# A change to a kernel

A Trainium2 kernel in raw Bass. Each change is traced through the code before it is run; then its result is given, and at the end why.

## The inputs

The reference program's inputs, by name, type and shape:

~~~text
x: float32 [8, 1024, 64]
adj: float32 [1024, 1024]
L0_gnn_H: float32 [1024, 64]
L0_gnn_W: float32 [64, 64]
L0_gnn_W_ind: float32 [64, 64]
L0_gnn_a_node: float32 [64]
L0_gnn_a_gn: float32 [64]
L0_gnn_a_ge: float32 [64]
L0_gnn_fcW: float32 [64, 128]
L0_gnn_fcb: float32 [128]
L0_gnn_av: float32 [128]
L1_gnn_node_embeddings: float32 [1024, 16]
L1_gnn_Wq: float32 [64, 64]
L1_gnn_bq: float32 [64]
L1_gnn_Wk: float32 [64, 64]
L1_gnn_bk: float32 [64]
L1_gnn_Wv: float32 [64, 64]
L2_gnn_embedding: float32 [1024, 16]
L2_gnn_weight: float32 [16, 3, 64, 64]
L2_gnn_bias: float32 [16, 64]
L3_gnn_net_params: float32 [8192]
~~~

## The kernel

This version passes the check below. Parts that the changes do not touch are left out, as marked.

~~~python
from contextlib import ExitStack
import concourse.bass as bass
from concourse import mybir
F32 = mybir.dt.float32
F32R = mybir.dt.float32r
BF16 = mybir.dt.bfloat16
I32 = mybir.dt.int32
ALU = mybir.AluOpType
ACT = mybir.ActivationFunctionType
AX = mybir.AxisListType
P = 128
B = 8
N = 1024
F = 64
E = 64
NT = N // P
BP = B // 2
BF = B * F
HALF = N // 2
D = 16
CHUNKS = 3
ROUND = CHUNKS * P
ROUNDS = -(-P * E // ROUND)
NEG = -1e9
BIG = 3e38
OUT = -1e30
EPS = 1e-5
C_ID = 0
C_ID2 = C_ID + P
C_ONE = C_ID2 + P
C_BEFORE = C_ONE + P
C_TRI = C_BEFORE + P
C_STEP = C_TRI + NT + 1
C_IOTA = C_STEP + ROUNDS + 1
C_PJ = C_IOTA + ROUND
C_M1 = C_PJ + CHUNKS * (ROUNDS + 1)
C_NEGH = C_M1 + 1
CW = C_NEGH + 2 * NT
W_H = 0
# ... lines 40 to 46 stand in the diff
W_GE = W_AV + 1
W_Q = W_GE + F
W_K = W_Q + P
W_V = W_K + P
W_BQ = W_V + P
W_BK = W_BQ + 1
W_EMB = W_BK + 1
W_L3 = W_EMB + NT * D
WW = W_L3 + 2 * P
def program(nc, x_nat, x_tr, adj_tr, h_nat, h_tr, consts, weights, w01, w2, emb_bias, out):
    ctx = ExitStack()
    with ctx:
        def sb(name, shape, dt=F32):
            return ctx.enter_context(nc.sbuf_tensor(name, shape, dt))
        stage_sems = []
        def sem(name):
            stage_sems.append(nc.alloc_semaphore(name))
            return stage_sems[-1]
# ... lines 65 to 68 left out
        PS = ctx.enter_context(nc.psum_tensor("PS", [P, 8, 512], F32))
        ADJH = sb("ADJH", [P, NT, N], F32R)
        ADJL = sb("ADJL", [P, NT, N], F32R)
        CN = sb("CN", [P, CW])
        WT = sb("WT", [P, WW])
        SLOT = NT * BF
        SLOTS_IN_ARENA = 7
        arena_at = -(-nc.sbuf_base // 32) * 32
        arena = sb("arena", [P, SLOTS_IN_ARENA * SLOT])
        def rounded(name, column, shape):
            n = 1
            for k in shape[1:]:
                n *= k
            assert column + n <= SLOTS_IN_ARENA * SLOT
            return nc.alloc_sbuf_tensor_at(name, shape, F32R, offset=arena_at + 4 * column)
# ... lines 84 to 87 left out
        ident = CN[:, C_ID:C_ID + P]
        ones = CN[:, C_ONE:C_ONE + P]
        def bits(ap):
            return ap.bitcast(F32)
        def wt(at, n, rows=P):
            return WT[0:rows, at:at + n]
        def tile(t):
            return slice(t * P, (t + 1) * P)
        def groups(ap):
            return ap.rearrange("p (b f) -> p b f", f=F)
        def spread(ap, n=F):
            return ap.unsqueeze(2).broadcast_to([ap.shape[0], ap.shape[1], n])
# ... lines 100 to 107 left out
        def link(dve, ins):
            ln_count[0] += 1
            ins.then_inc(ln_step, 1)
            dve.wait_ge(ln_step, ln_count[0])
# ... lines 112 to 115 left out
        def norm_scales(dve, n, at=0, sign=0.5):
# ... lines 117 to 125 left out
            dve.tensor_scalar(v, v, 1.0 / F, EPS, ALU.mult, ALU.add).then_inc(ln_var, 1)
        ln_var = ctx.enter_context(nc.semaphore("ln_var"))
        ln_rstd = ctx.enter_context(nc.semaphore("ln_rstd"))
        def norm_rstd(pool, n, at, nth):
            pool.wait_ge(ln_var, nth)
            pool.tensor_tensor(LN_Y[:, at:at + n], LN_V[:, at:at + n], CN[:, C_NEGH:C_NEGH + n], ALU.pow).then_inc(ln_rstd, 1)
# ... lines 132 to 139 left out
        def adjacent(pe, rest, t, acc, high, low, parts=None):
            for m in range(NT):
                if parts:
                    pe.wait_ge(parts[0], parts[2] + m + 1)
                pe.matmul(acc, ADJH[:, m, tile(t)], high(m), start=(m == 0), stop=False, skip_group_check=True)
            with pe.If(rest > 0):
                for m in range(NT):
                    pe.matmul(acc, ADJL[:, m, tile(t)], high(m), start=False, stop=False, skip_group_check=True)
            for m in range(NT):
                if parts:
                    pe.wait_ge(parts[1], parts[2] + m + 1)
                ins = pe.matmul(acc, ADJH[:, m, tile(t)], low(m), start=False, stop=(m == NT - 1), skip_group_check=True)
            return ins
        XN = node_major(5)
        XT = feature_major(0)
        HP = node_major(2)
        XWH = rounded("XWH", 5 * SLOT, [P, NT, BF])
        XWL = rounded("XWL", 6 * SLOT, [P, NT, BF])
        IND = node_major(3)
        RAW = arena[:, 3 * SLOT:4 * SLOT].rearrange("p (r n) -> p r n", n=N)
# ... lines 160 to 172 stand in the diff
                    for i in range(2))
        hN = arena[:, 4 * SLOT + 3 * N:4 * SLOT + 3 * N + NT * E].rearrange("p (t e) -> p t e", e=E)
        limN = arena[:, 4 * SLOT + 3 * N + NT * E:5 * SLOT].rearrange("p (t e) -> p t e", e=E)
        degH = sb("degH", [P, NT])
        none = sb("none", [P, NT])
        degE = sb("degE", [P, NT])
        degS = sb("degS", [P, NT])
        LO = sb("LO", [P, NT])
        HI = sb("HI", [P, NT])
        kst = sb("kst", [NT, ROUNDS])
        kq = sb("kq", [NT, 1])
        first_i = sb("first_i", [1, NT + 1], I32)
        nmx = sb("nmx", [P, BP])
# ... lines 186 to 191 stand in the diff
                            for i in range(4))
        HET = arena[:, edges_at + 4 * edge_cols:edges_at + 5 * edge_cols].rearrange("p (a c) -> p a c", c=P)
        THE = arena[:, edges_at + 5 * edge_cols:edges_at + 7 * edge_cols].rearrange("p (a c) -> p a c", c=P)
        ae = sb("ae", [P, BP])
        SM = sb("SM", [P, 17])
        AGBD = sb("AGBD", [P, B, F])
        DG = arena[:, SLOT:SLOT + B * E].rearrange("p (b e) -> p b e", e=E)
# ... lines 199 to 205 stand in the diff
            sem(s) for s in ("consts_in", "early_in", "weights_in", "x_in", "hT_in", "hN_in", "one_ready"))
        xT_in = [sem(f"xT_in{q}") for q in range(BP)]
        adj_in = [sem(f"adj_in{i}") for i in range(4)]
        adjh_ready, adjl_ready, rest_seen, rest_ready, xwh_ready = (
# ... lines 210 to 219 stand in the diff
        heT_ready, heT_out, fce_ready, the_done, se_ready, sm_ready, seB_ready, seB_out = (
            sem(s) for s in ("heT_ready", "heT_out", "fce_ready", "the_done", "se_ready", "sm_ready", "seB_ready", "seB_out"))
        zero_set, dstep, degT_ready, kq_ready, first_ready, sl = (
            sem(s) for s in ("zero_set", "dstep", "degT_ready", "kq_ready", "first_ready", "sl"))
# ... lines 224 to 231 stand in the diff
                for q in range(BP):
                    sp.dma_start(XT[:, q, :], x_tr[q * P:(q + 1) * P, :]).then_inc(xT_in[q], 16)
                sp.dma_start(hN, h_nat.rearrange("(t p) e -> p t e", p=P)).then_inc(hN_in, 16)
                for t in range(NT):
                    if t >= 4:
                        sp.wait_ge(adjl_ready, t - 3)
                    sp.dma_start(RAW[:, t % 4, :], adj_tr[t * P:(t + 1) * P, :]).then_inc(adj_in[t % 4], 16)
            @block.gpsimd
            def _(pool):
                pool.memset(SM[:, :], 0.0).then_inc(sl, 1)
                pool.memset(AGBD[:, :, :], 0.0).then_inc(zero_set, 1)
                pool.memset(HM[:, :, :], 0.0).then_inc(zero_set, 1)
                pool.memset(zero16[:, :], 0.0).then_inc(zero_set, 1)
                pool.wait_ge(sl, 1)
                pool.memset(SM[0:64, 16:17], 1.0).then_inc(zero_set, 1)
                for t in range(NT):
                    pool.wait_ge(adj_in[t % 4], 16 * (t // 4 + 1))
                    pool.wait_ge(adjh_ready, t + 1)
                    pool.tensor_tensor(ADJL[:, t, :], RAW[:, t % 4, :], bits(ADJH[:, t, :]), ALU.subtract).then_inc(adjl_ready, 1)
            @block.scalar
            def _(act):
                act.dma_start(WT[:, 0:W_EARLY], weights[:, 0:W_EARLY]).then_inc(early_in, 16)
                act.dma_start(maskT, h_tr).then_inc(hT_in, 16)
                act.dma_start(CN[:, :], consts).then_inc(consts_in, 16)
                act.dma_start(WT[:, W_EARLY:WW], weights[:, W_EARLY:WW]).then_inc(weights_in, 16)
                def split_adj(t):
                    act.wait_ge(adj_in[t % 4], 16 * (t // 4 + 1))
                    act.activation(ADJH[:, t, :], RAW[:, t % 4, :], ACT.Copy).then_inc(adjh_ready, 1)
                def h_copy(t):
                    act.wait_ge(h_ready, t + 1)
                    act.activation(HP[:, t, :], PS[:, 2 + t % 2, :], ACT.Copy, bias=1.0).then_inc(h_out, 1)
                def likely_nodes(q):
                    act.wait_ge(ex_max, q + 1)
# ... lines 265 to 318 stand in the diff
                split_adj(7)
# ... lines 320 to 336 stand in the diff
            def _(dve):
                def link(ins):
                    dn[0] += 1
                    ins.then_inc(dstep, 1)
                    dve.wait_ge(dstep, dn[0])
                def rest_seen_in(t):
                    dve.wait_ge(adjl_ready, t + 1)
                    dve.tensor_reduce(rest_max[:, t:t + 1], bits(ADJL[:, t, :]), AX.X, ALU.max,
# ... lines 345 to 412 stand in the diff
                xw_low(1)
# ... lines 414 to 442 stand in the diff
                    ins = dve.tensor_copy(SM[r, B + par:2 * B:2], PS[r, 5, 0:BP])
# ... lines 444 to 506 stand in the diff
                def xw_tile(t):
# ... lines 508 to 576 stand in the diff
                    ins = pe.matmul(PS[:, 5, q:q + 1], THE[:, q, :], wt(W_AV, 1), start=True, stop=True)
# ... lines 578 to 584 stand in the diff
        HPH = rounded("HPH", 0, [P, NT, BF])
        HPL = rounded("HPL", 2 * SLOT, [P, NT, BF])
        S1 = arena[:, 6 * SLOT:6 * SLOT + CHUNKS * BF].rearrange("p (c k) -> p c k", k=BF)
        AGS = rounded("AGS", 6 * SLOT + CHUNKS * BF, [P, BF])
        AGM1 = rounded("AGM1", 6 * SLOT + CHUNKS * BF + BF, [P, BF])
        SELF = rounded("SELF", 6 * SLOT + CHUNKS * BF + 2 * BF, [P, CHUNKS, P])
        SELG = rounded("SELG", 6 * SLOT + CHUNKS * BF + 2 * BF + ROUND, [P, CHUNKS, P])
        NSG = rounded("NSG", 6 * SLOT + CHUNKS * BF + 2 * BF + 2 * ROUND, [P, CHUNKS, P])
        S0 = arena[:, 4 * SLOT:4 * SLOT + CHUNKS * BF].rearrange("p (c k) -> p c k", k=BF)
        NSF = arena[:, 4 * SLOT + CHUNKS * BF:4 * SLOT + CHUNKS * BF + ROUND].rearrange("p (c n) -> p c n", n=P)
        EST = arena[:, 4 * SLOT + CHUNKS * BF + ROUND:4 * SLOT + CHUNKS * BF + 2 * ROUND].rearrange("p (c n) -> p c n", n=P)
        NST = arena[:, 4 * SLOT + 3 * N + BF:4 * SLOT + 3 * N + BF + ROUND].rearrange("p (c n) -> p c n", n=P)
# ... lines 597 to 607 left out
        fold_ready, agh_ready, agl_ready, agn_ready, hph_ready, hpl_ready = (
            sem(s) for s in ("fold_ready", "agh_ready", "agl_ready", "agn_ready", "hph_ready", "hpl_ready"))
        ns_half, ns_ready, r_ready, nt_ready, nst_out, est_ready, sT_ready, self_ready, nsg_ready, selg_ready, small_ready = (
            sem(s) for s in ("ns_half", "ns_ready", "r_ready", "nt_ready", "nst_out", "est_ready", "sT_ready", "self_ready",
                             "nsg_ready", "selg_ready", "small_ready"))
        ts_ready, lg_ready, thh_ready, xc_ready, be_ready, cc_ready, gath_ready, m_ready, z_ready, e_ready, t_ready, w_ready = (
            sem(s) for s in ("ts_ready", "lg_ready", "thh_ready", "xc_ready", "be_ready", "cc_ready", "gath_ready", "m_ready",
                             "z_ready", "e_ready", "t_ready", "w_ready"))
        acc_done, acc_out, rn_ready, g_done = (sem(s) for s in ("acc_done", "acc_out", "rn_ready", "g_done"))
# ... lines 617 to 626 left out
        with nc.Block() as block:
# ... lines 628 to 633 left out
            def _(pe):
# ... lines 635 to 676 left out
                pe.nop().then_inc(acc_done, 1)
                for t in range(NT):
# ... lines 679 to 683 left out
                    with pe.Fori(first[t], first[t + 1]) as j:
# ... lines 685 to 707 left out
                        for c in range(CHUNKS):
                            ins = pe.matmul(PS[:, 7, ZN_AT:ZN_AT + B], NST[:, c, :], CC[:, c, :], start=False, stop=True,
                                            skip_group_check=True)
                        ins.then_inc(acc_done, 1)
            @block.vector
            def _(dve):
# ... lines 714 to 732 left out
                dve.tensor_tensor(AGS[64:128, :], PS[64:128, 7, :], bits(AGS[64:128, :]), ALU.subtract).then_inc(agl_ready, 1)
# ... lines 734 to 739 left out
                for t in range(NT):
                    with dve.Fori(first[t], first[t + 1]) as j:
                        k_next, t_next = next_round(j, t, first)
                        at = t_next * (ROUNDS + 1) + k_next
                        def mix(c, nth):
                            dve.wait_ge(gath_ready, CHUNKS * j + nth)
                            dve.tensor_tensor(groups(S0[:, c, :]), groups(PS[:, bank_of[c], :]), spread(BE[:, c, :]),
                                              ALU.mult).then_inc(m_ready, 1)
                        def shift(c, nth):
                            dve.wait_ge(m_ready, CHUNKS * j + nth)
# ... lines 750 to 963 left out
                def turn(q):
                    if q >= 1:
                        pe.wait_ge(gT_o, q)
                    for t in range(NT):
                        ins = pe.transpose(PS[:, t // 4, (t % 4) * P:(t % 4 + 1) * P], GN[:, t, tile(q)], ident)
                    ins.then_inc(gT_r, 1)
                    if q >= 1:
                        pe.wait_ge(iT_o, q)
                    for t in range(NT):
                        ins = pe.transpose(PS[:, 2 + t // 4, (t % 4) * P:(t % 4 + 1) * P], IND[:, t, tile(q)], ident)
                    ins.then_inc(iT_r, 1)
# ... lines 975 to 1011 left out
        NMX, ZZ, RZ = SMALLS
# ... lines 1013 to 1329 left out
        with nc.Block() as block:
# ... lines 1331 to 1579 left out
            def _(pe):
# ... lines 1581 to 1607 left out
                def turn(t):
                    at = turn_banks.start
                    banks_free(unit(t, 0) - 2 if t else 0)
                    pe.wait_ge(xx_ready, 2 * t + 2)
                    for b in range(B):
                        ins = pe.transpose(PS[:, at + b // 4, tile(b % 4)], XX[:, b, :, :].rearrange("p k f -> p (k f)"), ident)
                    ins.then_inc(kT_ready, 1)
# ... lines 1615 to 1653 left out
                def spread_nodes(u, nodes, halves=range(2)):
# ... lines 1655 to 1657 left out
                    for half in halves:
# ... lines 1659 to 1663 left out
                        if last:
                            with pe.If(rest > 0):
                                for m in range(NT):
                                    pe.matmul(acc[:, half, :], NH[:, m, tile(q)], ADJL[:, m, c], start=False, stop=False,
                                              skip_group_check=True)
                        for m in nodes:
                            if u == 0 and half == 0:
                                pe.wait_ge(n_l, m + 1)
                            ins = pe.matmul(acc[:, half, :], NL[:, m, tile(q)], ADJH[:, m, c], start=False, stop=(m == NT - 1),
                                            skip_group_check=True)
# ... lines 1674 to 1716 left out
def kernel(**inputs):
# ... lines 1718 to 1723 left out
    consts[:, C_ID2:C_ID2 + P] = np.tile(np.eye(F), (2, 2))
# ... lines 1725 to 1729 left out
    consts[:, C_PJ:C_M1] = np.arange(1, ROUND * (ROUNDS + 1) + 1).reshape(CHUNKS * (ROUNDS + 1), P).T
# ... lines 1731 to 1733 left out
    def diagonal(at, w):
        n = w.shape[1]
        weights[0:64, at:at + n] = w
        weights[64:128, at + n:at + 2 * n] = w
    def twice(at, w):
        weights[0:64, at:at + w.shape[1]] = w
        weights[64:128, at:at + w.shape[1]] = w
    diagonal(W_H, a["L0_gnn_W"])
# ... lines 1742 to 1750 stand in the diff
    weights[:, W_AV] = a["L0_gnn_av"]
    weights[:, W_GE:W_GE + F] = a["L0_gnn_a_ge"][None, :]
    diagonal(W_Q, a["L1_gnn_Wq"])
    diagonal(W_K, a["L1_gnn_Wk"])
    diagonal(W_V, a["L1_gnn_Wv"])
    twice(W_BQ, a["L1_gnn_bq"][:, None])
    twice(W_BK, a["L1_gnn_bk"][:, None])
    weights[:, W_EMB:W_EMB + NT * D] = a["L2_gnn_embedding"].reshape(NT, P, D).transpose(1, 0, 2).reshape(P, NT * D)
    l3 = a["L3_gnn_net_params"].reshape(2, F, F)
    diagonal(W_L3, l3[0])
    diagonal(W_L3 + P, l3[1])
# ... lines 1762 to 1780 left out
~~~

## The check

Each version is built for the chip and then run in the instruction-level simulator with its race detector on. The run must end, and the outputs must be finite and agree with the reference within bounds. A version can fail by a data race, a semaphore race, a deadlock, NaN or inf, wrong values, a read of memory that it has not written, or a refusal by the build. The simulator fills memory that was never written with NaN and refuses most reads of bytes that still belong to an earlier tile. The race detector takes semaphore waits and drains, with what follows from them, as order. Queue order serves between TensorE's matmuls and transposes, except in the row-tile case below; on another engine it does not order a compute instruction's write after an earlier compute instruction's read, whatever the distance. It also counts as data races, when nothing orders them, two engines on one PSUM bank and 32-partition quadrant, reads included; two matmuls from different row tiles of one tiling mode into one bank and quadrant; and two Pool instructions in which different Q7 cores both read or both write the same 16 partitions, the cores being counted from each operand's start partition. A wait on an engine's compute instruction covers its earlier compute instructions. Most reads of SBUF or PSUM bytes last written under another tensor's name are refused, padding included.

## Change 1, to the kernel above

~~~diff
--- before.py
+++ after.py
@@ -40,7 +40,7 @@
 W_IND = W_H + P
 W_HT = W_IND + P
 W_A16 = W_HT + P
-W_EARLY = W_A16 + 2 * B * BP
+W_EARLY = W_A16 + F * BP
 W_FC = W_EARLY
 W_FCB = W_FC + 2 * P
 W_AV = W_FCB + 1
@@ -160,13 +160,12 @@
         EX = feature_major(1)
         ET = arena[:, 6 * SLOT:7 * SLOT].rearrange("p (t q c) -> p t q c", t=NT, q=BP)
         ROWS = 2 * B
-        SC = arena[0:ROWS, 5 * SLOT:5 * SLOT + N]
-        LK = arena[0:ROWS, 5 * SLOT + N:5 * SLOT + 2 * N]
-        PICK = arena[0:ROWS, 5 * SLOT + 2 * N:5 * SLOT + 2 * N + BF]
-        maskT = arena[0:E, 4 * SLOT:4 * SLOT + N]
-        OUTB = nc.alloc_sbuf_tensor_at("OUTB", [E, N], BF16, offset=arena_at + 4 * (4 * SLOT + N))
-        IDB = nc.alloc_sbuf_tensor_at("IDB", [E, P], BF16, offset=arena_at + 4 * (4 * SLOT + N + HALF))
-        WS = arena[:, 4 * SLOT + N + HALF + F:4 * SLOT + N + HALF + F + BP * ROWS].rearrange("p (q c) -> p q c", c=ROWS)
+        SC = arena[0:F, 5 * SLOT:5 * SLOT + N]
+        LK = arena[0:F, 5 * SLOT + N:5 * SLOT + 2 * N]
+        maskT = arena[64:128, 4 * SLOT:4 * SLOT + N]
+        TERMS = rounded("TERMS", 4 * SLOT + N, [P, N])
+        PICK = rounded("PICK", 5 * SLOT + 2 * N, [P, BF])
+        WS = arena[:, 5 * SLOT + 2 * N + BF:5 * SLOT + 2 * N + BF + BP * F].rearrange("p (q c) -> p q c", c=F)
         eff = arena[:, 4 * SLOT + 2 * N:4 * SLOT + 2 * N + NT * E]
         P1 = arena[:, 4 * SLOT + 2 * N + NT * E:4 * SLOT + 3 * N].rearrange("p (t e) -> p t e", e=E)
         LOT, HIT = (arena[:, 4 * SLOT + 3 * N + i * NT * (ROUNDS + 1):4 * SLOT + 3 * N + (i + 1) * NT * (ROUNDS + 1)]
@@ -186,6 +185,7 @@
         Zs = sb("Zs", [P, BP])
         rZ = sb("rZ", [P, BP])
         rdg = sb("rdg", [P, NT])
+        DIAG = arena[:, SLOT:SLOT + N].rearrange("p (t c) -> p t c", c=P)
         HM = sb("HM", [P, NT, 17])
         edges_at, edge_cols = SLOT + SLOT // 2, BP * F
         AG, AGM, AEX, HE = (arena[:, edges_at + i * edge_cols:edges_at + (i + 1) * edge_cols].rearrange("p (q f) -> p q f", f=F)
@@ -199,7 +199,7 @@
         SEB = arena[:, SLOT + B * E:SLOT + 2 * B * E].rearrange("p (b e) -> p b e", e=E)
         LGM = arena[:, SLOT + 2 * B * E:SLOT + 4 * B * E].rearrange("p (a b e) -> p a b e", a=2, e=E)
         zero16 = sb("zero16", [P, 512], BF16)
-        ONR = sb("ONR", [P, 2], F32R)
+        ONR = rounded("ONR", 4 * SLOT + 2 * N, [P, P])
         rest_max = sb("rest_max", [P, NT + 1])
         has_rest = sb("has_rest", [1, 1], I32)
         consts_in, early_in, weights_in, x_in, hT_in, hN_in, one_ready = (
@@ -210,10 +210,11 @@
             sem(s) for s in ("adjh_ready", "adjl_ready", "rest_seen", "rest_ready", "xwh_ready"))
         h_ready, h_out, xw_ready, xw_out = sem("h_ready"), sem("h_out"), sem("xw_ready"), sem("xw_out")
         pick_ready, mask_ready, ws_ready, ws_out = sem("pick_ready"), sem("mask_ready"), sem("ws_ready"), sem("ws_out")
-        sc_ready, sc_out, lk_out, lg_in, ex_max, ex_done = (
-            sem(s) for s in ("sc_ready", "sc_out", "lk_out", "lg_in", "ex_max", "ex_done"))
+        sc_ready, sc_out, lk_out, high_out, low_out, lg_in, ex_max, ex_done = (
+            sem(s) for s in ("sc_ready", "sc_out", "lk_out", "high_out", "low_out", "lg_in", "ex_max", "ex_done"))
         hg_ready, hg_out = sem("hg_ready"), sem("hg_out")
-        ind_ready, ind_scale, ind_out = sem("ind_ready"), sem("ind_scale"), sem("ind_out")
+        ind_ready, deg_ready, diag_ready, rdg_ready, ind_out = (
+            sem(s) for s in ("ind_ready", "deg_ready", "diag_ready", "rdg_ready", "ind_out"))
         et_ready, et_outA, et_outD = sem("et_ready"), sem("et_outA"), sem("et_outD")
         rz_ready, agg_ready, agg_out, aex_done, he_ready = (
             sem(s) for s in ("rz_ready", "agg_ready", "agg_out", "aex_done", "he_ready"))
@@ -224,8 +225,13 @@
         dn = [0]
         def logit_banks(q):
             return PS[:, 4 + 2 * (q % 2):6 + 2 * (q % 2), :]
+        TURNS = (0, 2, 1, 3)
         def turn_bank(q):
-            return 2 * (q % 2)
+            return (0, 0, 4, 6)[q]
+        def xw_bank(t):
+            return 4 + t % 4
+        def ind_bank(t):
+            return (t + 2) % 4
         with nc.Block() as block:
             @block.sync
             def _(sp):
@@ -265,54 +271,61 @@
                     act.activation(EX[:, q, :], logit_banks(q).rearrange("p a n -> p (a n)"), ACT.Exp, bias=nmx[:, q:q + 1],
                                    accum_out=Zs[:, q:q + 1]).then_inc(ex_done, 1)
                 def turned_copy(q):
-                    act.wait_ge(et_ready, q + 1)
+                    act.wait_ge(et_ready, TURNS.index(q) + 1)
                     act.activation(ET[:, 0:4, q, :], PS[:, turn_bank(q), :].rearrange("p (t c) -> p t c", c=P),
                                    ACT.Copy).then_inc(et_outA, 1)
                 def xw_high(t):
                     act.wait_ge(xw_ready, t + 1)
-                    act.activation(XWH[:, t, :], PS[:, t % 4, :], ACT.Copy).then_inc(xwh_ready, 1)
-                for half in range(2):
+                    act.activation(XWH[:, t, :], PS[:, xw_bank(t), :], ACT.Copy).then_inc(xwh_ready, 1)
+                def scores_copy(half):
                     act.wait_ge(sc_ready, half + 1)
-                    act.activation(SC[:, half * HALF:(half + 1) * HALF], PS[0:ROWS, half, :], ACT.Copy).then_inc(sc_out, 1)
+                    act.activation(SC[:, half * HALF:(half + 1) * HALF], PS[0:F, half, :], ACT.Copy).then_inc(sc_out, 1)
+                def scores_high(half):
+                    s = slice(half * HALF, (half + 1) * HALF)
+                    act.wait_ge(lk_out, half + 1)
+                    act.activation(TERMS[0:F, s], LK[:, s], ACT.Copy).then_inc(high_out, 1)
+                scores_copy(0)
+                scores_copy(1)
+                scores_high(0)
                 h_copy(0)
+                scores_high(1)
                 h_copy(1)
                 act.wait_ge(hg_ready, 1)
                 act.wait_ge(zero_set, 2)
                 act.activation(HM[:, :, 0:B], PS[:, 0, 0:NT * ROWS].rearrange("p (t c) -> p t c", c=ROWS)[:, :, B:ROWS],
                                ACT.Copy, scale=0.5).then_inc(hg_out, 1)
+                h_copy(2)
                 likely_nodes(0)
-                h_copy(2)
                 likely_nodes(1)
                 h_copy(3)
-                split_adj(0)
                 likely_nodes(2)
                 turned_copy(0)
                 h_copy(4)
+                likely_nodes(3)
+                split_adj(0)
                 h_copy(5)
+                turned_copy(2)
+                turned_copy(1)
+                h_copy(6)
                 split_adj(1)
-                h_copy(6)
+                turned_copy(3)
                 h_copy(7)
-                split_adj(2)
-                likely_nodes(3)
-                turned_copy(1)
-                turned_copy(2)
-                split_adj(3)
-                turned_copy(3)
-                for t in range(4, 7):
+                for t in range(2, 7):
                     split_adj(t)
                 def industry_out(t):
-                    act.wait_ge(ind_scale, t + 1)
-                    act.activation(IND[:, t, :], PS[:, 2 + t % 2, :], ACT.Copy, bias=1.0,
+                    act.wait_ge(rdg_ready, 1)
+                    act.wait_ge(ind_ready, t + 1)
+                    act.activation(IND[:, t, :], PS[:, ind_bank(t), :], ACT.Copy, bias=1.0,
                                    scale=rdg[:, t:t + 1]).then_inc(ind_out, 1)
+                xw_high(0)
                 act.wait_ge(agg_ready, 1)
                 act.wait_ge(rz_ready, 1)
                 for q in range(BP):
                     for par in range(2):
                         r = slice(64 * par, 64 * par + 64)
-                        ins = act.activation(AG[r, q, :], PS[r, 4, q * P + 64 * par:q * P + 64 * par + 64],
+                        ins = act.activation(AG[r, q, :], PS[r, 2, q * P + 64 * par:q * P + 64 * par + 64],
                                              ACT.Copy, scale=rZ[r, q:q + 1])
                 ins.then_inc(agg_out, 1)
-                xw_high(0)
                 xw_high(1)
                 act.wait_ge(agg_out, 1)
                 act.activation(AEX[:, :, :], AG[:, :, :], ACT.Exp, bias=CN[:, C_M1:C_M1 + 1]).then_inc(aex_done, 1)
@@ -320,17 +333,17 @@
                 for t in range(2, NT):
                     xw_high(t)
                 act.wait_ge(heT_ready, 1)
-                act.activation(HET[:, :, :], PS[:, 5, 0:2 * P].rearrange("p (a c) -> p a c", c=P),
+                act.activation(HET[:, :, :], PS[:, 6, 0:2 * P].rearrange("p (a c) -> p a c", c=P),
                                ACT.Copy).then_inc(heT_out, 1)
                 industry_out(0)
                 act.wait_ge(fce_ready, 1)
                 act.wait_ge(weights_in, 16)
                 for par in range(2):
-                    act.activation(THE[:, par:BP:2, :], PS[:, 6 + par, 0:2 * P].rearrange("p (a c) -> p a c", c=P), ACT.Tanh,
+                    act.activation(THE[:, par:BP:2, :], PS[:, 6 + par, 2 * P:4 * P].rearrange("p (a c) -> p a c", c=P), ACT.Tanh,
                                    bias=wt(W_FCB, 1)).then_inc(the_done, 1)
                 industry_out(1)
                 act.wait_ge(seB_ready, 1)
-                act.activation(SEB[:, :, :], PS[:, 5, :].rearrange("p (b e) -> p b e", e=E), ACT.Copy).then_inc(seB_out, 1)
+                act.activation(SEB[:, :, :], PS[:, 4, :].rearrange("p (b e) -> p b e", e=E), ACT.Copy).then_inc(seB_out, 1)
                 for t in range(2, NT):
                     industry_out(t)
             @block.vector
@@ -345,68 +358,44 @@
                                       apply_absolute_value=True).then_inc(rest_seen, 1)
                 def xw_low(t):
                     dve.wait_ge(xwh_ready, t + 1)
-                    dve.tensor_tensor(XWL[:, t, :], PS[:, t % 4, :], bits(XWH[:, t, :]), ALU.subtract).then_inc(xw_out, 1)
+                    dve.tensor_tensor(XWL[:, t, :], PS[:, xw_bank(t), :], bits(XWH[:, t, :]), ALU.subtract).then_inc(xw_out, 1)
                 def largest(q):
                     dve.wait_ge(lg_in, q + 1)
                     dve.tensor_reduce(nmx[:, q:q + 1], logit_banks(q).rearrange("p a n -> p (a n)"), AX.X, ALU.max,
                                       negate=True).then_inc(ex_max, 1)
                 def turned_copy(q):
-                    dve.wait_ge(et_ready, q + 1)
+                    dve.wait_ge(et_ready, TURNS.index(q) + 1)
                     dve.tensor_copy(ET[:, 4:8, q, :], PS[:, turn_bank(q) + 1, :].rearrange("p (t c) -> p t c", c=P)).then_inc(et_outD, 1)
                 dve.wait_ge(ws_ready, 1)
-                dve.tensor_copy(WS, PS[:, 7, 0:BP * ROWS].rearrange("p (q c) -> p q c", c=ROWS)).then_inc(ws_out, 1)
+                dve.tensor_copy(WS, PS[:, 7, 0:BP * F].rearrange("p (q c) -> p q c", c=F)).then_inc(ws_out, 1)
+                dve.wait_ge(consts_in, 16)
+                link(dve.tensor_copy(PICK[0:F, :].rearrange("p (b e) -> p b e", e=E), spread(CN[0:F, C_ID:C_ID + B], E)))
+                dve.tensor_copy(PICK[32:48, :].rearrange("p (b e) -> p b e", e=E), spread(CN[32:48, C_ID + 32:C_ID + 32 + B], E)).then_inc(pick_ready, 1)
+                dve.tensor_copy(PICK[64:128, :].rearrange("p (q c) -> p q c", c=P),
+                                CN[64:128, C_ID2:C_ID2 + P].unsqueeze(1).broadcast_to([F, BP, P])).then_inc(pick_ready, 1)
                 dve.wait_ge(hT_in, 16)
-                dve.tensor_scalar(OUTB[:, :], maskT, 0.0, OUT, ALU.is_le, ALU.mult).then_inc(mask_ready, 1)
-                dve.wait_ge(consts_in, 16)
-                dve.tensor_copy(IDB[:, :], CN[0:E, C_ID2:C_ID2 + P]).then_inc(mask_ready, 1)
-                dve.tensor_copy(PICK.rearrange("p (b e) -> p b e", e=E), spread(CN[0:ROWS, C_ID:C_ID + B], E)).then_inc(pick_ready, 1)
+                dve.tensor_scalar(TERMS[64:128, :], maskT, 0.0, OUT, ALU.is_le, ALU.mult).then_inc(mask_ready, 1)
                 for half in range(2):
                     s = slice(half * HALF, (half + 1) * HALF)
                     dve.wait_ge(sc_out, half + 1)
-                    dve.scalar_tensor_tensor(LK[:, s], PS[0:ROWS, half, :], 0.2, SC[:, s], ALU.mult, ALU.max).then_inc(lk_out, 1)
+                    dve.scalar_tensor_tensor(LK[:, s], PS[0:F, half, :], 0.2, SC[:, s], ALU.mult, ALU.max).then_inc(lk_out, 1)
+                for half in range(2):
+                    s = slice(half * HALF, (half + 1) * HALF)
+                    dve.wait_ge(high_out, half + 1)
+                    dve.tensor_tensor(TERMS[32:48, s], LK[32:48, s], bits(TERMS[32:48, s]), ALU.subtract).then_inc(low_out, 1)
                 largest(0)
                 largest(1)
-                dve.wait_ge(hN_in, 16)
-                link(dve.tensor_scalar(hN, hN, 0.0, None, ALU.is_gt))
-                dve.tensor_scalar(limN, hN, BIG, NEG, ALU.mult, ALU.add)
-                link(dve.tensor_reduce(degH[:, :], hN, AX.X, ALU.add))
                 largest(2)
                 turned_copy(0)
-                link(dve.tensor_scalar(none[:, :], degH[:, :], 0.0, None, ALU.is_equal))
-                dve.scalar_tensor_tensor(degE[:, :], none[:, :], float(E), degH[:, :], ALU.mult, ALU.add).then_inc(degT_ready, 1)
-                link(dve.tensor_tensor(eff.rearrange("p (t e) -> p t e", e=E), hN, spread(none[:, :], E), ALU.max))
-                dve.wait_ge(degT_ready, 1)
-                dve.tensor_tensor_scan(degS[:, :], CN[:, C_ONE:C_ONE + NT], degE[:, :], 0.0, ALU.mult, ALU.add)
-                link(dve.tensor_tensor_scan(P1.rearrange("p t e -> p (t e)"), CN[:, C_ONE:C_ONE + 1].broadcast_to([P, NT * E]), eff,
-                                            0.0, ALU.mult, ALU.add))
-                dve.tensor_copy(ONR[:, :], CN[:, C_ONE:C_ONE + 2]).then_inc(one_ready, 1)
-                rest_seen_in(0)
                 largest(3)
-                dve.wait_ge(kq_ready, 1)
-                dve.tensor_copy(LO[:, :], PS[:, 5, 0:NT])
-                link(dve.tensor_tensor(HI[:, :], PS[:, 5, 0:NT], degE[:, :], ALU.add))
-                link(dve.tensor_tensor(degS[:, :], HI[:, :], degS[:, :], ALU.subtract))
-                link(dve.tensor_scalar(kst[:, :], CN[0:NT, C_STEP:C_STEP + ROUNDS], PS[0:NT, 5, NT:NT + 1], None, ALU.is_lt))
-                dve.tensor_reduce(kq[:, :], kst[:, :], AX.X, ALU.add).then_inc(kq_ready, 1)
+                turned_copy(2)
                 turned_copy(1)
                 dve.wait_ge(ex_done, BP)
                 dve.reciprocal(rZ[:, :], Zs[:, :]).then_inc(rz_ready, 1)
-                turned_copy(2)
-                rest_seen_in(1)
+                rest_seen_in(0)
                 turned_copy(3)
-                dve.wait_ge(kq_ready, 3)
-                dve.tensor_copy(first_i[:, :], PS[0:1, 6, 0:NT + 1]).then_inc(first_ready, 1)
-                link(dve.tensor_tensor(P1, P1, spread(degS[:, :], E), ALU.add))
-                dve.tensor_tensor(P1, P1, eff.rearrange("p (t e) -> p t e", e=E), ALU.mult)
-                for table, at in ((LOT, LO), (HIT, HI)):
-                    dve.tensor_tensor(table.rearrange("p (t k) -> p t k", t=NT), spread(at[:, :], ROUNDS + 1),
-                                      CN[:, C_STEP:C_STEP + ROUNDS + 1].unsqueeze(1).broadcast_to([P, NT, ROUNDS + 1]), ALU.subtract)
-                for t in range(2, 5):
+                for t in range(1, 5):
                     rest_seen_in(t)
-                def industry_scale(t):
-                    dve.wait_ge(ind_ready, t + 1)
-                    link(dve.tensor_scalar(rdg[:, t:t + 1], PS[:, t % 2, 0:1], 1.0, None, ALU.max))
-                    dve.reciprocal(rdg[:, t:t + 1], rdg[:, t:t + 1]).then_inc(ind_scale, 1)
                 dve.wait_ge(agg_out, 1)
                 link(dve.tensor_scalar(AGM[:, :, :], AG[:, :, :], -1.0, None, ALU.add))
                 xw_low(0)
@@ -414,29 +403,52 @@
                 dve.wait_ge(aex_done, 1)
                 link(dve.tensor_scalar(AEX[:, :, :], AEX[:, :, :], 1.0, -1.0, ALU.min, ALU.add))
                 dve.tensor_tensor(HE[:, :, :], AEX[:, :, :], AGM[:, :, :], ALU.max).then_inc(he_ready, 1)
-                xw_low(2)
-                dve.wait_ge(weights_in, 16)
-                link(dve.tensor_tensor(AGM[:, :, :], AGM[:, :, :],
-                                       wt(W_GE, F).unsqueeze(1).broadcast_to([P, BP, F]), ALU.mult))
-                xw_low(3)
-                link(dve.tensor_reduce(ae[:, :], AGM[:, :, :], AX.X, ALU.add))
-                xw_low(4)
-                dve.wait_ge(zero_set, 4)
-                for par in range(2):
-                    r = slice(64 * par, 64 * par + 64)
-                    dve.tensor_scalar(SM[r, par:B:2], ae[r, :], 0.5, None, ALU.mult)
-                    dve.tensor_copy(AGBD[r, par:B:2, :], AG[r, :, :])
+                for t in range(2, 5):
+                    xw_low(t)
+                rest_seen_in(5)
                 xw_low(5)
-                rest_seen_in(5)
                 xw_low(6)
                 rest_seen_in(6)
                 xw_low(7)
                 rest_seen_in(7)
                 dve.wait_ge(rest_seen, NT)
                 dve.tensor_reduce(rest_max[:, NT:NT + 1], rest_max[:, 0:NT], AX.X, ALU.max).then_inc(rest_ready, 1)
+                dve.tensor_copy(ONR[:, :], ones).then_inc(one_ready, 1)
                 dve.wait_ge(rest_ready, 2)
-                dve.tensor_scalar(has_rest[:, :], PS[0:1, 4, 0:1], 0.0, None, ALU.is_gt).then_inc(rest_ready, 1)
-                industry_scale(0)
+                dve.tensor_scalar(has_rest[:, :], PS[0:1, 3, 0:1], 0.0, None, ALU.is_gt).then_inc(rest_ready, 1)
+                dve.wait_ge(weights_in, 16)
+                link(dve.tensor_tensor(AGM[:, :, :], AGM[:, :, :],
+                                       wt(W_GE, F).unsqueeze(1).broadcast_to([P, BP, F]), ALU.mult))
+                link(dve.tensor_reduce(ae[:, :], AGM[:, :, :], AX.X, ALU.add))
+                dve.wait_ge(zero_set, 4)
+                for par in range(2):
+                    r = slice(64 * par, 64 * par + 64)
+                    dve.tensor_scalar(SM[r, par:B:2], ae[r, :], 0.5, None, ALU.mult)
+                    dve.tensor_copy(AGBD[r, par:B:2, :], AG[r, :, :])
+                dve.wait_ge(hN_in, 16)
+                link(dve.tensor_scalar(hN, hN, 0.0, None, ALU.is_gt))
+                dve.tensor_scalar(limN, hN, BIG, NEG, ALU.mult, ALU.add)
+                link(dve.tensor_reduce(degH[:, :], hN, AX.X, ALU.add))
+                link(dve.tensor_scalar(none[:, :], degH[:, :], 0.0, None, ALU.is_equal))
+                dve.scalar_tensor_tensor(degE[:, :], none[:, :], float(E), degH[:, :], ALU.mult, ALU.add).then_inc(degT_ready, 1)
+                dve.wait_ge(deg_ready, 1)
+                link(dve.tensor_tensor(DIAG, PS[:, 0:2, :].rearrange("p a (t c) -> p (a t) c", c=P),
+                                       ident.unsqueeze(1).broadcast_to([P, NT, P]), ALU.mult))
+                dve.tensor_reduce(rdg[:, :], DIAG, AX.X, ALU.add).then_inc(diag_ready, 1)
+                dve.wait_ge(diag_ready, 1)
+                link(dve.tensor_scalar(rdg[:, :], rdg[:, :], 1.0, None, ALU.max))
+                dve.reciprocal(rdg[:, :], rdg[:, :]).then_inc(rdg_ready, 1)
+                link(dve.tensor_tensor(eff.rearrange("p (t e) -> p t e", e=E), hN, spread(none[:, :], E), ALU.max))
+                dve.wait_ge(degT_ready, 1)
+                dve.tensor_tensor_scan(degS[:, :], CN[:, C_ONE:C_ONE + NT], degE[:, :], 0.0, ALU.mult, ALU.add)
+                link(dve.tensor_tensor_scan(P1.rearrange("p t e -> p (t e)"), CN[:, C_ONE:C_ONE + 1].broadcast_to([P, NT * E]), eff,
+                                            0.0, ALU.mult, ALU.add))
+                dve.wait_ge(kq_ready, 1)
+                dve.tensor_copy(LO[:, :], PS[:, 5, P:P + NT])
+                link(dve.tensor_tensor(HI[:, :], PS[:, 5, P:P + NT], degE[:, :], ALU.add))
+                link(dve.tensor_tensor(degS[:, :], HI[:, :], degS[:, :], ALU.subtract))
+                link(dve.tensor_scalar(kst[:, :], CN[0:NT, C_STEP:C_STEP + ROUNDS], PS[0:NT, 5, 2 * P:2 * P + 1], None, ALU.is_lt))
+                dve.tensor_reduce(kq[:, :], kst[:, :], AX.X, ALU.add).then_inc(kq_ready, 1)
                 dve.wait_ge(se_ready, 1)
                 for par in range(2):
                     r = slice(64 * par, 64 * par + 64)
@@ -444,63 +456,68 @@
                 link(ins)
                 dve.tensor_tensor(DG[:, :, :], CN[:, C_ID2:C_ID2 + E].unsqueeze(1).broadcast_to([P, B, E]),
                                   spread(SM[:, B:2 * B], E), ALU.mult).then_inc(sm_ready, 1)
-                industry_scale(1)
+                link(dve.tensor_tensor(P1, P1, spread(degS[:, :], E), ALU.add))
+                dve.tensor_tensor(P1, P1, eff.rearrange("p (t e) -> p t e", e=E), ALU.mult)
+                for table, at in ((LOT, LO), (HIT, HI)):
+                    dve.tensor_tensor(table.rearrange("p (t k) -> p t k", t=NT), spread(at[:, :], ROUNDS + 1),
+                                      CN[:, C_STEP:C_STEP + ROUNDS + 1].unsqueeze(1).broadcast_to([P, NT, ROUNDS + 1]), ALU.subtract)
+                dve.wait_ge(kq_ready, 3)
+                dve.tensor_copy(first_i[:, :], PS[0:1, 5, 3 * P:3 * P + NT + 1]).then_inc(first_ready, 1)
                 dve.wait_ge(seB_out, 1)
-                industry_scale(2)
                 for t in range(NT):
                     link(dve.tensor_tensor(LGM[:, t % 2, :, :], SEB[:, :, :],
                                            limN[:, t:t + 1, :].broadcast_to([P, B, E]), ALU.min))
                     dve.tensor_reduce(HM[:, t, B:2 * B], LGM[:, t % 2, :, :], AX.X, ALU.max, negate=True)
-                    if t % 3 == 2:
-                        industry_scale(3 + t // 3)
-                for t in range(5, NT):
-                    industry_scale(t)
             @block.tensor
             def _(pe):
+                def h_part(t, q):
+                    return pe.matmul(PS[:, 2 + t % 2, tile(q)], XT[:, q, tile(t)], wt(W_H, P), start=True, stop=True)
                 def node_scores():
                     pe.wait_ge(early_in, 16)
-                    pe.matmul(PS[:, 7, 0:BP * ROWS], wt(W_HT, P), wt(W_A16, BP * ROWS), start=True, stop=True).then_inc(ws_ready, 1)
+                    pe.matmul(PS[:, 7, 0:BP * F], wt(W_HT, P), wt(W_A16, BP * F), start=True, stop=True).then_inc(ws_ready, 1)
                     pe.wait_ge(ws_out, 1)
                     for q in range(BP):
                         pe.wait_ge(xT_in[q], 16)
                         for half in range(2):
-                            ins = pe.matmul(PS[0:ROWS, half, :], WS[:, q, :], XT[:, q, half * HALF:(half + 1) * HALF],
+                            ins = pe.matmul(PS[0:F, half, :], WS[:, q, :], XT[:, q, half * HALF:(half + 1) * HALF],
                                             start=(q == 0), stop=(q == BP - 1), skip_group_check=True)
                             if q == BP - 1:
                                 ins.then_inc(sc_ready, 1)
+                        for t in range(2):
+                            ins = h_part(t, q)
+                            if q == BP - 1:
+                                ins.then_inc(h_ready, 1)
                 def h_tile(t):
-                    if t >= 2:
-                        pe.wait_ge(h_out, t - 1)
+                    pe.wait_ge(h_out, t - 1)
                     for q in range(BP):
-                        ins = pe.matmul(PS[:, 2 + t % 2, tile(q)], XT[:, q, tile(t)], wt(W_H, P), start=True, stop=True)
+                        ins = h_part(t, q)
                     ins.then_inc(h_ready, 1)
                 def gate_nodes():
                     pe.wait_ge(consts_in, 16)
                     pe.wait_ge(sc_out, 2)
                     pe.wait_ge(lk_out, 1)
                     for t in range(NT):
-                        ins = pe.transpose(PS[:, 0, t * ROWS:(t + 1) * ROWS], SC[:, tile(t)], CN[0:ROWS, C_ID:C_ID + ROWS])
+                        ins = pe.transpose(PS[:, 0, t * ROWS:(t + 1) * ROWS], SC[0:ROWS, tile(t)], CN[0:ROWS, C_ID:C_ID + ROWS])
                     ins.then_inc(hg_ready, 1)
                 def logits(q):
-                    pe.wait_ge(mask_ready, 2)
-                    pe.wait_ge(pick_ready, 1)
-                    pe.wait_ge(lk_out, 2)
+                    if q == 0:
+                        pe.wait_ge(mask_ready, 1)
+                        pe.wait_ge(pick_ready, 2)
+                        pe.wait_ge(low_out, 2)
                     if q >= 2:
                         pe.wait_ge(ex_done, q - 1)
                     for half in range(2):
                         s = slice(half * HALF, (half + 1) * HALF)
-                        pe.matmul(logit_banks(q)[:, half, :], PICK[:, tile(q)], LK[:, s], start=True, stop=False, skip_group_check=True)
-                        ins = pe.matmul(logit_banks(q)[:, half, :], IDB[:, :], OUTB[:, s], start=False, stop=True, skip_group_check=True)
+                        ins = pe.matmul(logit_banks(q)[:, half, :], PICK[:, tile(q)], TERMS[:, s], start=True, stop=True)
                     ins.then_inc(lg_in, 1)
                 def turn(q):
                     pe.wait_ge(ex_done, q + 1)
                     if q == 0:
                         pe.wait_ge(hg_out, 1)
-                    elif q == 1:
-                        pe.wait_ge(h_out, NT)
-                    else:
-                        pe.wait_ge(et_outA, q - 1)
-                        pe.wait_ge(et_outD, q - 1)
+                        pe.wait_ge(lk_out, 2)
+                    if q == 1:
+                        pe.wait_ge(et_outA, 1)
+                        pe.wait_ge(et_outD, 1)
                     for t in range(NT):
                         ins = pe.transpose(PS[:, turn_bank(q) + t // 4, (t % 4) * P:(t % 4 + 1) * P], EX[:, q, tile(t)], ident)
                     ins.then_inc(et_ready, 1)
@@ -508,69 +525,72 @@
                     if t >= 4:
                         pe.wait_ge(xw_out, t - 3)
                     for q in range(BP):
-                        ins = pe.matmul(PS[:, t % 4, tile(q)], XT[:, q, tile(t)], wt(W_IND, P), start=True, stop=True)
+                        ins = pe.matmul(PS[:, xw_bank(t), tile(q)], XT[:, q, tile(t)], wt(W_IND, P), start=True, stop=True)
                     ins.then_inc(xw_ready, 1)
                 node_scores()
-                h_tile(0)
-                h_tile(1)
                 gate_nodes()
+                h_tile(2)
                 logits(0)
                 logits(1)
-                h_tile(2)
                 h_tile(3)
+                h_tile(4)
                 logits(2)
                 turn(0)
-                for t in range(4, NT):
-                    h_tile(t)
                 logits(3)
+                h_tile(5)
+                turn(2)
                 turn(1)
-                pe.wait_ge(degT_ready, 1)
-                pe.wait_ge(ex_done, 3)
-                pe.matmul(PS[:, 5, 0:NT], CN[:, C_BEFORE:C_BEFORE + P], degE[:, :], start=True, stop=True)
-                pe.matmul(PS[0:NT, 5, NT:NT + 1], degE[:, :], CN[:, C_ONE:C_ONE + 1], start=True, stop=True).then_inc(kq_ready, 1)
-                turn(2)
+                h_tile(6)
                 turn(3)
-                pe.wait_ge(kq_ready, 2)
-                pe.matmul(PS[0:1, 6, 0:NT + 1], kq[:, :], CN[0:NT, C_TRI:C_TRI + NT + 1], start=True, stop=True).then_inc(kq_ready, 1)
-                for q in range(BP):
-                    pe.wait_ge(et_outA, q + 1)
-                    pe.wait_ge(et_outD, q + 1)
+                h_tile(7)
+                pe.wait_ge(h_out, NT)
+                for nth, q in enumerate(TURNS):
+                    pe.wait_ge(et_outA, nth + 1)
+                    pe.wait_ge(et_outD, nth + 1)
                     for t in range(NT):
-                        ins = pe.matmul(PS[:, 4, tile(q)], ET[:, t, q, :], HP[:, t, tile(q)],
+                        ins = pe.matmul(PS[:, 2, tile(q)], ET[:, t, q, :], HP[:, t, tile(q)],
                                         start=(t == 0), stop=(t == NT - 1))
                 ins.then_inc(agg_ready, 1)
                 for t in range(NT):
                     xw_tile(t)
+                pe.wait_ge(rest_ready, 1)
+                pe.matmul(PS[0:1, 3, 0:1], rest_max[:, NT:NT + 1], CN[:, C_ONE:C_ONE + 1], start=True, stop=True).then_inc(rest_ready, 1)
+                pe.wait_ge(rest_ready, 3)
+                rest = pe.value_load(has_rest[0:1, 0:1], min_val=0, max_val=1)
+                pe.wait_ge(one_ready, 1)
+                for half in range(2):
+                    c = slice(half * HALF, (half + 1) * HALF)
+                    for m in range(NT):
+                        pe.matmul(PS[:, half, :], ONR[:, :], ADJH[:, m, c], start=(m == 0), stop=False, skip_group_check=True)
+                    with pe.If(rest > 0):
+                        for m in range(NT):
+                            pe.matmul(PS[:, half, :], ONR[:, :], ADJL[:, m, c], start=False, stop=False, skip_group_check=True)
+                pe.nop().then_inc(deg_ready, 1)
+                pe.wait_ge(xw_out, NT)
                 pe.wait_ge(he_ready, 1)
                 for a in range(2):
-                    ins = pe.transpose(PS[:, 5, tile(a)], HE[:, 2 * a:2 * a + 2, :].rearrange("p a f -> p (a f)"), ident)
+                    ins = pe.transpose(PS[:, 6, tile(a)], HE[:, 2 * a:2 * a + 2, :].rearrange("p a f -> p (a f)"), ident)
                 ins.then_inc(heT_ready, 1)
-                pe.wait_ge(agg_out, 1)
-                pe.wait_ge(rest_ready, 1)
-                pe.matmul(PS[0:1, 4, 0:1], rest_max[:, NT:NT + 1], CN[:, C_ONE:C_ONE + 1], start=True, stop=True).then_inc(rest_ready, 1)
-                pe.wait_ge(rest_ready, 3)
-                rest = pe.value_load(has_rest[0:1, 0:1], min_val=0, max_val=1)
+                pe.wait_ge(degT_ready, 1)
+                pe.matmul(PS[:, 5, P:P + NT], CN[:, C_BEFORE:C_BEFORE + P], degE[:, :], start=True, stop=True)
+                pe.matmul(PS[0:NT, 5, 2 * P:2 * P + 1], degE[:, :], CN[:, C_ONE:C_ONE + 1], start=True, stop=True).then_inc(kq_ready, 1)
                 def industry(t):
                     if t == 0:
-                        pe.wait_ge(xw_out, NT)
-                        pe.wait_ge(one_ready, 1)
-                    if t >= 2:
-                        pe.wait_ge(ind_out, t - 1)
-                    deg = PS[:, t % 2, 0:2]
-                    for m in range(NT):
-                        pe.matmul(deg, ADJH[:, m, tile(t)], ONR[:, :], start=(m == 0), stop=False, skip_group_check=True)
-                    with pe.If(rest > 0):
-                        for m in range(NT):
-                            pe.matmul(deg, ADJL[:, m, tile(t)], ONR[:, :], start=False, stop=False, skip_group_check=True)
-                    adjacent(pe, rest, t, PS[:, 2 + t % 2, :], lambda m: XWH[:, m, :],
+                        pe.wait_ge(agg_out, 1)
+                    if t == 2:
+                        pe.wait_ge(diag_ready, 1)
+                    if t >= 4:
+                        pe.wait_ge(ind_out, t - 3)
+                    adjacent(pe, rest, t, PS[:, ind_bank(t), :], lambda m: XWH[:, m, :],
                              lambda m: XWL[:, m, :]).then_inc(ind_ready, 1)
                 industry(0)
                 pe.wait_ge(weights_in, 16)
-                pe.wait_ge(first_ready, 1)
                 pe.wait_ge(heT_out, 1)
                 for q in range(BP):
-                    ins = pe.matmul(PS[:, 6 + q % 2, tile(q // 2)], wt(W_FC + (q % 2) * P, P), HET[:, q // 2, :], start=True, stop=True)
+                    ins = pe.matmul(PS[:, 6 + q % 2, 2 * P + q // 2 * P:3 * P + q // 2 * P], wt(W_FC + (q % 2) * P, P), HET[:, q // 2, :], start=True, stop=True)
                 ins.then_inc(fce_ready, 1)
+                pe.wait_ge(kq_ready, 2)
+                pe.matmul(PS[0:1, 5, 3 * P:3 * P + NT + 1], kq[:, :], CN[0:NT, C_TRI:C_TRI + NT + 1], start=True, stop=True).then_inc(kq_ready, 1)
                 industry(1)
                 pe.wait_ge(the_done, 2)
                 for q in range(BP):
@@ -578,7 +598,7 @@
                 ins.then_inc(se_ready, 1)
                 industry(2)
                 pe.wait_ge(sm_ready, 1)
-                pe.matmul(PS[:, 5, :], ones, DG[:, :, :].rearrange("p b e -> p (b e)"), start=True, stop=True).then_inc(seB_ready, 1)
+                pe.matmul(PS[:, 4, :], ones, DG[:, :, :].rearrange("p b e -> p (b e)"), start=True, stop=True).then_inc(seB_ready, 1)
                 for t in range(3, NT):
                     industry(t)
         GN = node_major(1)
@@ -1742,9 +1762,9 @@
     diagonal(W_IND, a["L0_gnn_W_ind"])
     diagonal(W_HT, a["L0_gnn_W"].T)
     for q in range(BP):
-        at = W_A16 + 2 * B * q + 2 * q
-        diagonal(at, a["L0_gnn_a_node"][:, None])
-        diagonal(at + B, a["L0_gnn_a_gn"][:, None])
+        for at in (W_A16 + F * q, W_A16 + F * q + 32):
+            diagonal(at + 2 * q, a["L0_gnn_a_node"][:, None])
+            diagonal(at + B + 2 * q, a["L0_gnn_a_gn"][:, None])
     weights[0:64, W_FC:W_FC + P] = a["L0_gnn_fcW"]
     weights[64:128, W_FC + P:W_FC + 2 * P] = a["L0_gnn_fcW"]
     weights[:, W_FCB] = a["L0_gnn_fcb"]
~~~

### Trace

**Step 1, inventory.**
- W_EARLY grows: the A16 block is F*BP = 256 columns, not 64.
- SC and LK get 64 rows. maskT moves to partitions 64:128. TERMS (F32R), PICK (F32R) and WS are placed in slots 4 and 5. OUTB and IDB go.
- DIAG takes slot 1, columns 0..1023. ONR becomes [P,P] in slot 4 at 2N.
- New semaphores: high_out, low_out, deg_ready, diag_ready, rdg_ready. ind_scale goes.
- TURNS (0,2,1,3), turn_bank (0,0,4,6), xw_bank 4..7, ind_bank 2,3,0,1.
- ACT: new copy order and scores_high. DVE: two-term logits, degree through DIAG, edge bookkeeping later.
- PE: h parts interleaved with scores, one logits matmul, degree in banks 0 and 1, kq results in bank 5, seB in bank 4.
- Host: node vectors written at +0 and +32.

**Step 2, do the logits keep their value?** For q=1, `at` = W_A16+64 and +96. Columns at+2 and at+3 hold a_node, at+10 and at+11 a_gn. Scores rows 0..7 are nodes, 8..15 gn, repeated at 32..47, the rest zero if the host array starts at zero (its creation is left out). PICK[0:64] picks rows 0..7, then `link` precedes the PICK[32:48] rewrite, which picks 32..39. PICK[64:128] takes ID2, and `np.tile(np.eye(F), (2, 2))` sends row 64+e to both column halves. Hence high + low + mask. TERMS rows 0..63 come from ACT, 32..47 are rewritten as the low part, 64..127 hold the mask, so no contracted row is unwritten. Both operands are F32R tensors.

**Step 3, can TERMS race?** ACT writes after lk_out. DVE subtracts in place after `high_out, half + 1`. PE waits low_out 2, mask_ready 1, pick_ready 2. The mask rows 64:128 are disjoint from ACT's rows. All three producers are covered.

**Step 4, arena overlap.** SLOT = 4096 columns. Slot 5: SC 0..1023, LK 1024..2047, PICK 2048..2559, WS 2560..2815. XWH later covers the slot; ACT's `xw_high(0)` waits for xw_ready, which PE gives after its logits, themselves after low_out. LK, SC, PICK and WS are dead by then. Slot 4: maskT 0..1023, TERMS 1024..2047, ONR 2048..2175, eff 2048..2559. ONR and eff do overlap. DVE writes eff after `dve.wait_ge(deg_ready, 1)`, after the matmuls that read ONR, provided that increment counts as their completion; see step 8. LOT and HIT overlap hN (368 of 512 columns), but hN's last reader, the eff instruction, is linked.

**Step 5, early PSUM banks.** WS uses bank 7, and ws_out precedes any reuse. Scores go to banks 0 and 1, h parts to 2 and 3, so their `start` flags clear different banks. gate_nodes writes bank 0 after sc_out 2 and lk_out 1; DVE's half 1 read is of bank 1. turn(0) writes 0 and 1 after hg_out and lk_out 2. turn(2) writes 4 and 5 after ex_done 3. turn(1) reuses 0 and 1 after et_outA 1 and et_outD 1. turn(3) writes 6 and 7 after ex_done 4. logits(2) waits ex_done 1, logits(3) ex_done 2. The aggregate goes to bank 2 after `pe.wait_ge(h_out, NT)`. xw_tile(0) takes bank 4 after all four et waits; xw_tile(4) waits xw_out 1, xw_tile(7) xw_out 4.

**Step 6, can the new orders deadlock?** PE runs h2, L0, L1, h3, h4, L2, turn0, L3, h5, turn2, turn1, h6, turn3, h7. h4 waits h_out 3, given by `h_copy(2)` before `likely_nodes(0)`. L2 needs ex_done 1. h5 needs h_out 4, which follows likely 1. ACT then needs et_ready 1, h4, L3, h5, turn2, turn1, h6, turn3, h7, in PE's own order. DVE's largest(3) needs lg_in 4, and its copies follow 0,2,1,3. split_adj(0) feeds Pool, which feeds rest_seen_in(0). SP reuses a RAW slot only after adjl. No cycle appears. Later, PE waits degT_ready; DVE gives it before waiting deg_ready, which PE has already given. kq_ready runs 1 PE, 2 DVE, 3 PE; DVE reaches se_ready only after giving 2.

**Step 7, late banks.** Rest uses bank 3, and PE waits rest_ready 3 before industry(1) writes there. industry(0) writes bank 2 after agg_out. industry(2) writes bank 0 after diag_ready, industry(3) bank 1 under the same wait. t=4 waits ind_out 1, t=7 ind_out 4. HET sits in bank 6 columns 0..255; the fc results use 256..511 of banks 6 and 7 after heT_out. Bank 5: LO, HI and kst reads end before kq_ready 2. The kq and se matmuls follow; DVE waits se_ready, then reads first_i, and no printed PE write to bank 5 follows. seB moved to bank 4, so it cannot meet the first_i read. The removed PE wait on first_ready guarded bank 6, which first_i no longer uses. How the next block loads first_i is left out.

**Step 8, is deg_ready a completion?** The last degree matmuls may lie inside `with pe.If(rest > 0)`, so the signal is `pe.nop().then_inc(deg_ready, 1)`. The Trainium skill's PSUM page warns that a nop's increment waits only for dispatch, so on silicon DVE might read banks 0 and 1 early or overwrite ONR. That is a true hazard. The check's wording, that a wait on an engine's compute instruction covers its earlier compute instructions, would cover it if a nop counts as such. The kernel's `pe.nop().then_inc(acc_done, 1)` does not settle this, because its preceding lines are left out. This remains open.

**Step 9, degree arithmetic.** ONR (all ones) transposed times ADJH[:, m, c] over 8 m gives the column sum on all partitions. `"p a (t c) -> p (a t) c"` makes [128,8,128]; times ident and reduced, it leaves deg[128t+p]. Each half has start at m=0; no stop is set, but stop has no effect on stored data by the skill's PSUM page. DVE has one PSUM input. ADJH and ADJL are complete through rest_ready, one_ready covers ONR. DIAG lies over EX, whose PE reads precede deg_ready. diag_ready separates the reduce from both the in-place max and DG's later write.

**Step 10, DVE order elsewhere.** The AGM rewrite follows `rest_ready, 2`, which passes through PE after HE's read. degS scan, P1 scan, LO, HI and degS are separated by links; kst is linked before kq. ACT's rdg read waits rdg_ready. WT grows by 768 bytes, ONR leaves its own tensor; the full sum cannot be formed. Net semaphore growth is four.

**Step 11, weighing.** No certain fault was found. The riskiest access is DVE's DIAG read of banks 0 and 1, closed only by `dve.wait_ge(deg_ready, 1)` on the nop's increment. If the detector treats a nop as dispatch only, a data race comes first. The forecast is a pass, with that as the main reserve.

Verdict before the run: it passes the check (chance of passing: 70 in 100).

### Result

The version read memory that it had not written, or went out of bounds.

~~~text
RuntimeError: Attempt to read data for sbuf tensor ONR_53 (id: 39) accessed memory that's potentially conflicting with
  - arena (line 60, 
~~~

## Trying a fix

Step 8 found it. `ONR_53` (id 39) spans columns 2048..2175 of slot 4; only `eff`, under `arena` (line 60), is written there afterwards, guarded by the nop's `deg_ready`. A repair must carry that increment on the final degree matmul, which also protects DIAG's PSUM read.

~~~diff
--- before.py
+++ after.py
@@ -561,10 +561,11 @@
                 for half in range(2):
                     c = slice(half * HALF, (half + 1) * HALF)
-                    for m in range(NT):
+                    for m in range(NT - 1):
                         pe.matmul(PS[:, half, :], ONR[:, :], ADJH[:, m, c], start=(m == 0), stop=False, skip_group_check=True)
                     with pe.If(rest > 0):
                         for m in range(NT):
                             pe.matmul(PS[:, half, :], ONR[:, :], ADJL[:, m, c], start=False, stop=False, skip_group_check=True)
-                pe.nop().then_inc(deg_ready, 1)
+                    ins = pe.matmul(PS[:, half, :], ONR[:, :], ADJH[:, NT - 1, c], start=False, stop=True, skip_group_check=True)
+                ins.then_inc(deg_ready, 1)
                 pe.wait_ge(xw_out, NT)
                 pe.wait_ge(he_ready, 1)
~~~

The last ADJH matmul of each half now runs after the branch, and the second half's one gives `deg_ready` on completion. DVE then reads banks 0 and 1 and writes `eff` only after every `ONR` read of this block. The sum keeps its terms, and the matmul count and the semaphore count stay the same. The reserve is a left-out later reader of `ONR`, or another fault behind this one. Chance of passing: 66 in 100.

The patched version passed the check.

The run confirms that the increment on the last matmul removes the refusal; the patched version was not run on a chip. That `eff` did the overwriting stays likely. The patch is a cure, and gives up only having the m = 7 high matmul ahead of the `If`.

"only `eff`" holds for the first block: EST, columns 1920..2303, covers ONR too. "must" is too strong: a drain could carry the increment.

## Why change 1 failed

The Trainium skill's PSUM page gives the deciding rule: a nop waits only until earlier instructions are dispatched, so its increment can fire while matmuls are queued or running.

Before the change ONR had its own tensor, and `ind_ready` rode on the matmul that `adjacent` returns, which completes after the degree matmuls issued before it.

By that page's rule a chip would be exposed too: overwritten weights, and DVE reading banks 0 and 1 while PE writes them. Not run on a chip.

The trace in hindsight. Step 8 went wrong. It called the hazard true and then left it open on the sentence that a wait on an engine's compute instruction covers its earlier compute instructions. It took for possible that a nop counts as such an instruction; the PSUM page puts nop in the sequencer-only class and says its increment is no completion signal.

Step 4 had the deciding overlap and rightly made it depend on step 8. Step 9 said that EX's reads precede `deg_ready` and that `one_ready` covers ONR, but nothing of when ONR's reads end. Step 11 named a data race on DIAG's read of banks 0 and 1 as the reserve; the failure reported was the read of ONR. Step 6 has a slip that decides nothing: it lists what ACT needs "in PE's own order", but PE issues h4 before turn0 and ACT takes them the other way round.

To carry over. When a signal is placed on a nop or another sequencer-only instruction other than a drain after an engine's work, with no wait or drain of that engine between that covers the work, as on a `pe.nop()` after matmuls of which the last may lie in an `If`, treat it as dispatch only, and check every buffer its waiter reads or overwrites, including storage laid over the operands of that work. Where completion is needed, put the increment on the producing instruction or on a drain.
